# A change to a kernel

A Trainium2 kernel in Tile for eight cores. Each change is traced through the code before it is run; then its result is given, and at the end why.

## The inputs

From the reference program:

~~~python
kernel_name = 'mk_prb_d1_jaxref_r8_8b841f'
~~~

The reference program's inputs, by name, type and shape, before any split over the cores:

~~~text
L0_attn_x: bfloat16 [4, 1024, 128]
L0_attn_W_in: bfloat16 [128, 128]
L0_attn_Kx: bfloat16 [64, 1, 3]
L0_attn_Kz: bfloat16 [64, 1, 3]
L0_attn_W_xproj: bfloat16 [24, 64]
L0_attn_W_dt: bfloat16 [64, 8]
L0_attn_b_dt: bfloat16 [64]
L0_attn_A_log: bfloat16 [64, 8]
L0_attn_D: bfloat16 [64]
L0_attn_W_out: bfloat16 [128, 128]
L0_ffn_w12: bfloat16 [8, 512, 128]
L0_ffn_w3: bfloat16 [8, 128, 256]
L0_ffn_gate_w: bfloat16 [8, 128]
~~~

## The kernel

This version passes the check below. Lines that stand in the diff are not repeated here, as marked.

~~~python
# ... lines 1 to 3 stand in the diff
A = mybir.ActivationFunctionType
OP = mybir.AluOpType
# ... lines 6 to 11 stand in the diff
        "L0_attn_W_dt": ("hbm", None),
        "L0_attn_b_dt": ("hbm",),
        "L0_attn_A_log": ("hbm", None),
        "L0_ffn_w12": (ALL, None, None),
        "L0_ffn_w3": (ALL, None, None),
    }
def _consts():
    c = np.zeros((128, 128 + 64 + 256), np.float32)
    c[:, :128] = np.eye(128)
    for k in range(2):
        for p in range(128):
            c[p, 128 + 32 * k + 16 * k + p // 8] = -1.0
# ... lines 24 to 337 stand in the diff
                nc.scalar.activation(res[b][:], po[b][:].rearrange("p a d -> p (a d)"), A.Copy)
                sem = (s_0, s_1)[b]
                inc = cc.remote_dma_broadcast_einops(rall[b][:], res[b][:], remote_sem=sem, repeat="R p f -> S p R f")
# ... lines 341 to 343 stand in the diff
~~~

## The check

Each version is built for the chip and then run in the instruction-level simulator with its race detector on. The run must end, and the outputs must be finite and agree with the reference within bounds. A version can fail by a data race, a semaphore race, a deadlock, NaN or inf, wrong values, a read of memory that it has not written, or a refusal by the build. The simulator fills memory that was never written with NaN and refuses most reads of bytes that still belong to an earlier tile. Tile gives a tile its slot at its first write; tiles of one tag take their slots in the order in which the code first writes them, while other ready work may be reordered; a deadlock over slots is found when the kernel is built.

## Change 1, to the kernel above

~~~diff
--- before.py
+++ after.py
@@ -1,3 +1,4 @@
+import ml_dtypes
 import numpy as np
 import concourse.bass as bass
 from concourse import mybir
@@ -6,6 +7,8 @@
 BF = mybir.dt.bfloat16
 F32 = mybir.dt.float32
 ALL = ("core_a", "core_b", "hbm")
+LNEXP = "natural_log_exp_and_others"
+SILU = "silu_and_others"
 def input_shard_spec():
     return {
         "L0_attn_x": (("core_a", "core_b"), None, None),
@@ -24,314 +27,325 @@
         for h in range(2):
             for ch in range(16):
                 c[32 * h + 16 * k + ch, 192 + 128 * k + 8 * ch:192 + 128 * k + 8 * ch + 8] = 1.0
-    return c
+    return c.astype(ml_dtypes.bfloat16)
+NXV = 3
+ON_POOL = (0, 1, 2, 3, 4, 5, 8, 11, 14)
+LAG = 2
+Y0, Y1, YO = 3, 7, 15
 def kernel(tc, ins, outs):
     nc = tc.nc
     E = mybir.EngineType
     x = ins["L0_attn_x"]
     out = outs[0]
-    pid_sp = nc.partition_id(engines=[E.SP, E.DVE])
-    half = pid_sp % 2
     cdram = nc.inline_tensor(_consts(), name="consts")
     gscratch = nc.dram_tensor("gscratch", [8, 512], BF)
     with (
         tc.sbuf_pool(name="sb", bufs=1) as sb,
         tc.psum_pool(name="ps", bufs=1) as ps,
+        tc.manual_schedule(engines={E.PE, E.Activation, E.DVE, E.Pool, E.SP}),
     ):
         def T(shape, dt, name):
             return sb.tile(shape, dt, name=name)
         def M(shape, dt, name):
             return ps.tile(shape, dt, name=name, tag="m", bufs=2)
+        def PO(shape, dt, name):
+            return ps.tile(shape, dt, name=name, tag="po", bufs=2)
+        def H(shape, dt, name):
+            return ps.tile(shape, dt, name=name, tag="h", bufs=4)
+        X = T([128, 4, 2, 128], BF, "X")
+        Xo = T([128, 2, 2, 128], BF, "Xo")
+        w12n = T([128, 2, 2, 128], BF, "w12n")
+        w3n = T([128, 256], BF, "w3n")
         cst = T([128, 448], BF, "cst")
-        nc.gpsimd.dma_start(out=cst[:], in_=cdram[:])
+        win = T([128, 128], BF, "win")
+        kk = T([128, 3], BF, "kk")
+        wx0 = T([24, 64], BF, "wx0")
+        al = T([128, 2], BF, "al")
+        bdt = T([64, 1], BF, "bdt")
+        wdtn = T([32, 8], BF, "wdtn")
+        won = T([128, 128], BF, "won")
+        dcb = T([128, 1], BF, "dcb")
+        gwn = T([8, 128], BF, "gwn")
         ident = cst[:, :128]
-        X = T([128, 4, 2, 128], BF, "X")
-        for h in range(2):
-            nc.sync.dma_start(
-                out=X[:, 2 * h:2 * h + 2],
-                in_=x[0, 512 * h:512 * h + 512, :].rearrange("(b p j) d -> p b j d", p=128, j=2),
-            )
-        w12n = T([128, 2, 2, 128], BF, "w12n")
+        def xsrc(h):
+            return x[0, 512 * h:512 * h + 512, :].rearrange("(b p j) d -> p b j d", p=128, j=2)
+        nc.sync.dma_start(out=X[:, 0:2], in_=xsrc(0))
+        nc.scalar.dma_start(out=X[:, 2:4], in_=xsrc(1))
         nc.sync.dma_start(out=w12n[:], in_=ins["L0_ffn_w12"][0].rearrange("(g p j) d -> p g j d", g=2, j=2))
-        w3n = T([128, 256], BF, "w3n")
+        nc.scalar.dma_start(out=cst[:], in_=cdram[:])
         nc.sync.dma_start(out=w3n[:], in_=ins["L0_ffn_w3"][0])
-        Xo = T([128, 2, 2, 128], BF, "Xo")
+        nc.scalar.dma_start(out=win[:], in_=ins["L0_attn_W_in"][:, :])
+        nc.gpsimd.dma_start(out=kk[0:64, :], in_=ins["L0_attn_Kx"][:, 0, :])
+        nc.gpsimd.dma_start(out=kk[64:128, :], in_=ins["L0_attn_Kz"][:, 0, :])
+        nc.scalar.dma_start(out=wx0[:], in_=ins["L0_attn_W_xproj"][:, :])
+        nc.gpsimd.dma_start(out=al[:], in_=ins["L0_attn_A_log"][:, :].flatten().rearrange("(k p) -> p k", k=2))
+        nc.gpsimd.dma_start(out=gwn[:], in_=ins["L0_ffn_gate_w"][:, :])
+        nc.gpsimd.dma_start(out=wdtn[:], in_=ins["L0_attn_W_dt"][:, :])
+        pid = nc.partition_id(engines=[E.SP, E.DVE])
+        half = pid % 2
         nc.sync.dma_start(
             out=Xo[:],
             in_=x[0, bass.ds(half * 512, 512), :].rearrange("(b p j) d -> p b j d", p=128, j=2),
         )
-        al = T([128, 2], BF, "al")
-        nc.scalar.dma_start(out=al[:], in_=ins["L0_attn_A_log"][:, :].flatten().rearrange("(k p) -> p k", k=2))
-        bdt = T([64, 1], BF, "bdt")
+        nc.sync.dma_start(out=won[:], in_=ins["L0_attn_W_out"][:, :])
+        nc.gpsimd.memset(dcb[:], 1.0)
         for h in range(2):
-            nc.scalar.dma_start(out=bdt[32 * h:32 * h + 32, :], in_=ins["L0_attn_b_dt"][:].unsqueeze(1))
-        win = T([128, 128], BF, "win")
-        nc.scalar.dma_start(out=win[:], in_=ins["L0_attn_W_in"][:, :])
-        kk = T([128, 3], BF, "kk")
-        nc.scalar.dma_start(out=kk[0:64, :], in_=ins["L0_attn_Kx"][:, 0, :])
-        nc.scalar.dma_start(out=kk[64:128, :], in_=ins["L0_attn_Kz"][:, 0, :])
-        wx = T([24, 128], BF, "wx")
-        for d in range(2):
-            nc.sync.dma_start(out=wx[:, 64 * d:64 * d + 32], in_=ins["L0_attn_W_xproj"][:, bass.ds(half * 32, 32)])
-            nc.sync.dma_start(out=wx[:, 64 * d + 32:64 * d + 64], in_=ins["L0_attn_W_xproj"][:, bass.ds(32 - half * 32, 32)])
-        wdtn = T([32, 8], BF, "wdtn")
-        nc.scalar.dma_start(out=wdtn[:], in_=ins["L0_attn_W_dt"][:, :])
-        won = T([128, 128], BF, "won")
-        nc.scalar.dma_start(out=won[:], in_=ins["L0_attn_W_out"][:, :])
-        dcb = T([128, 1], BF, "dcb")
-        nc.gpsimd.memset(dcb[:], 1.0)
-        nc.scalar.dma_start(out=dcb[0:64, :], in_=ins["L0_attn_D"][:].unsqueeze(1))
-        gwn = T([8, 128], BF, "gwn")
-        nc.scalar.dma_start(out=gwn[:], in_=ins["L0_ffn_gate_w"][:, :])
+            nc.gpsimd.dma_start(out=bdt[32 * h:32 * h + 32, :], in_=ins["L0_attn_b_dt"][:].unsqueeze(1))
+        nc.gpsimd.dma_start(out=dcb[0:64, :], in_=ins["L0_attn_D"][:].unsqueeze(1))
+        nc.scalar.preload_act_table_set(LNEXP)
         eps = T([128, 1], F32, "eps")
         nc.vector.memset(eps[:], 1e-5)
         xnT = T([128, 1026], BF, "xnT")
         nc.vector.memset(xnT[:, 0:1], 0.0)
         nc.vector.memset(xnT[:, 1025:1026], 0.0)
-        a_abs = T([128, 2], F32, "a_abs")
-        nc.vector.tensor_scalar(a_abs[:], al[:], -1.0, None, op0=OP.mult)
-        nc.vector.tensor_tensor(a_abs[:], al[:], a_abs[:], op=OP.max)
-        a_e = T([128, 2], F32, "a_e")
-        nc.scalar.activation(a_e[:], a_abs[:], A.Exp, scale=-1.0)
-        a_l = T([128, 2], F32, "a_l")
-        nc.scalar.activation(a_l[:], a_e[:], A.Ln, bias=1.0)
-        na = T([128, 2], F32, "na")
-        nc.vector.scalar_tensor_tensor(na[:], al[:], 0.0, a_l[:], op0=OP.max, op1=OP.add)
-        nc.vector.tensor_scalar(na[:], na[:], 1e-4, -1.0, op0=OP.add, op1=OP.mult)
-        bdf = T([64, 1], F32, "bdf")
-        nc.vector.tensor_copy(bdf[:], bdt[:])
-        kf = T([128, 3], F32, "kf")
-        nc.vector.tensor_copy(kf[:], kk[:])
-        wk = T([128, 3, 128], BF, "wk")
-        for k in range(3):
-            nc.vector.tensor_scalar(wk[:, k, :], win[:], kf[:, k:k + 1], None, op0=OP.mult)
-        pw = M([128, 3, 128], BF, "pw")
-        for k in range(3):
-            nc.tensor.transpose(pw[:, k, :], wk[:, k, :], ident)
-        wkT = T([128, 3, 128], BF, "wkT")
-        nc.vector.tensor_copy(wkT[:], pw[:])
-        wkR = T([128, 3, 64], BF, "wkR")
-        nc.vector.tensor_copy(wkR[:, :, 0:32], wkT[:, :, bass.ds(half * 32, 32)])
-        nc.vector.tensor_copy(wkR[:, :, 32:64], wkT[:, :, bass.ds(32 - half * 32, 32)])
-        pxw = M([128, 24], BF, "pxw")
-        nc.tensor.transpose(pxw[:], wx[:], cst[0:24, 0:24])
-        wb = T([128, 16, 8], BF, "wb")
-        wc = T([128, 16, 8], BF, "wc")
-        nc.vector.tensor_copy(wb[:], pxw[:, 8:16].unsqueeze(1).to_broadcast([128, 16, 8]))
-        nc.vector.tensor_copy(wc[:], pxw[:, 16:24].unsqueeze(1).to_broadcast([128, 16, 8]))
-        pdt = M([8, 32], BF, "pdt")
-        nc.tensor.transpose(pdt[:], wdtn[:], cst[0:32, 0:32])
-        wdtT = T([8, 32], BF, "wdtT")
-        nc.vector.tensor_copy(wdtT[:], pdt[:])
-        pmd = M([128, 32], F32, "pmd")
-        nc.tensor.matmul(pmd[:], lhsT=wx[0:8, :], rhs=wdtT[:], start=True, stop=True)
-        wdt = T([128, 32], BF, "wdt")
-        nc.vector.tensor_copy(wdt[:], pmd[:])
-        pwo = M([128, 128], BF, "pwo")
-        nc.tensor.transpose(pwo[:], won[:], ident)
-        dcf = T([128, 1], F32, "dcf")
-        nc.vector.tensor_copy(dcf[:], dcb[:])
-        woD = T([128, 128], BF, "woD")
-        nc.vector.tensor_scalar(woD[:], pwo[:], dcf[:], None, op0=OP.mult)
-        pwy = M([32, 2, 128], BF, "pwy")
-        for h in range(2):
-            nc.tensor.transpose(pwy[:, h, :], won[:, 32 * h:32 * h + 32], ident)
-        woY = T([32, 2, 128], BF, "woY")
-        nc.vector.tensor_copy(woY[:], pwy[:])
-        gm = T([8, 1], F32, "gm")
-        nc.vector.tensor_reduce(gm[:], gwn[:], axis=mybir.AxisListType.X, op=OP.add)
-        nc.vector.tensor_scalar(gm[:], gm[:], 1.0 / 128, None, op0=OP.mult)
-        gwc = T([8, 128], F32, "gwc")
-        nc.vector.tensor_scalar(gwc[:], gwn[:], gm[:], None, op0=OP.subtract)
-        ghl = T([8, 2, 128], BF, "ghl")
-        nc.vector.tensor_copy(ghl[:, 0, :], gwc[:])
-        nc.vector.tensor_tensor(ghl[:, 1, :], gwc[:], ghl[:, 0, :], op=OP.subtract)
-        pgw = M([128, 2, 8], BF, "pgw")
-        for i in range(2):
-            nc.tensor.transpose(pgw[:, i, :], ghl[:, i, :], cst[0:8, 0:8])
-        gwT = T([128, 2, 8], BF, "gwT")
-        nc.vector.tensor_copy(gwT[:], pgw[:])
-        pe1 = M([128, 6, 128], BF, "pe1")
-        for g in range(2):
-            for j in range(2):
-                nc.tensor.transpose(pe1[:, 2 * g + j, :], w12n[:, g, j, :], ident)
-        for j in range(2):
-            nc.tensor.transpose(pe1[:, 4 + j, :], w3n[:, j::2], ident)
-        wsend = T([128, 768], BF, "wsend")
-        nc.scalar.activation(wsend[:], pe1[:].rearrange("p a b -> p (a b)"), A.Copy)
         wall = T([128, 8, 768], BF, "wall")
         ysend = T([32, 1024], BF, "ysend")
-        yall = T([32, 8, 1024], BF, "yall")
+        yall = T([32, 2, 8, 512], BF, "yall")
         res = [T([128, 256], BF, f"res{b}") for b in range(2)]
         rall = [T([128, 8, 256], BF, f"rall{b}") for b in range(2)]
-        st = T([128, 8, 6], F32, "st")
-        rstd = T([128, 8], F32, "rstd")
-        mean = T([128, 8], F32, "mean")
-        xn = T([128, 8, 128], BF, "xn")
-        Xv = X[:].rearrange("p b j d -> p (b j) d")
-        for h in range(2):
-            sl = slice(4 * h, 4 * h + 4)
-            for i in range(4 * h, 4 * h + 4):
+        with tc.collective(replica_groups=[list(range(8))],
+                           shared_outs=[wall[:], yall[:], rall[0][:], rall[1][:]], sems=5) as cc:
+            s_w, s_y0, s_y1, s_0, s_1 = cc.sems
+            kf = T([128, 3], F32, "kf")
+            nc.gpsimd.tensor_copy(kf[:], kk[:])
+            wk = T([128, 3, 128], BF, "wk")
+            for k in range(3):
+                nc.gpsimd.tensor_scalar(wk[:, k, :], win[:], kf[:, k:k + 1], None, op0=OP.mult)
+            pw = M([128, 3, 128], BF, "pw")
+            for k in range(3):
+                nc.tensor.transpose(pw[:, k, :], wk[:, k, :], ident)
+            pe1 = H([128, 6, 128], BF, "pe1")
+            for g in range(2):
+                for j in range(2):
+                    nc.tensor.transpose(pe1[:, 2 * g + j, :], w12n[:, g, j, :], ident)
+            for j in range(2):
+                nc.tensor.transpose(pe1[:, 4 + j, :], w3n[:, j::2], ident)
+            wsend = T([128, 768], BF, "wsend")
+            nc.scalar.activation(wsend[:], pe1[:].rearrange("p a b -> p (a b)"), A.Copy)
+            inc = cc.remote_dma_broadcast_einops(wall[:], wsend[:], remote_sem=s_w, repeat="R p f -> S p R f")
+            cc.wait_inc(s_w, inc, acquire=[wall[:]])
+            st = T([128, 8, 6], F32, "st")
+            rstd = T([128, 8], F32, "rstd")
+            nb = T([128, 8], F32, "nb")
+            m2 = T([128, 8], F32, "m2")
+            d1 = T([128, 8], F32, "d1")
+            q1 = T([128, 8], F32, "q1")
+            lv = T([128, 8], F32, "lv")
+            xn = T([128, 8, 128], BF, "xn")
+            Xv = X[:].rearrange("p b j d -> p (b j) d")
+            for i in range(8):
                 nc.vector.bn_stats(st[:, i, :], Xv[:, i, :])
-            d1 = T([128, 4], F32, f"d1{h}")
-            q1 = T([128, 4], F32, f"q1{h}")
-            nc.vector.tensor_tensor(d1[:], st[:, sl, 1], st[:, sl, 4], op=OP.subtract)
-            nc.vector.tensor_tensor(q1[:], st[:, sl, 2], st[:, sl, 5], op=OP.add)
+            nc.vector.tensor_tensor(d1[:], st[:, :, 1], st[:, :, 4], op=OP.subtract)
+            nc.vector.tensor_tensor(q1[:], st[:, :, 2], st[:, :, 5], op=OP.add)
             nc.vector.tensor_tensor(d1[:], d1[:], d1[:], op=OP.mult)
             nc.vector.scalar_tensor_tensor(q1[:], d1[:], 32.0, q1[:], op0=OP.mult, op1=OP.add)
-            nc.vector.tensor_tensor(mean[:, sl], st[:, sl, 1], st[:, sl, 4], op=OP.add)
-            nc.vector.tensor_scalar(mean[:, sl], mean[:, sl], 0.5, None, op0=OP.mult)
-            lv = T([128, 4], F32, f"lv{h}")
             nc.scalar.activation(lv[:], q1[:], A.Ln, scale=1.0 / 128, bias=eps[:])
-            nc.scalar.activation(rstd[:, sl], lv[:], A.Exp, scale=-0.5)
-            px = M([128, 4, 128], BF, "px")
+            nc.scalar.activation(rstd[:], lv[:], A.Exp, scale=-0.5)
+            nc.vector.tensor_tensor(m2[:], st[:, :, 1], st[:, :, 4], op=OP.add)
+            wxr = T([24, 2, 2, 32], BF, "wxr")
+            nc.vector.tensor_copy(wxr[:, :, 0, :], wx0[:, bass.ds(half * 32, 32)].unsqueeze(1).to_broadcast([24, 2, 32]))
+            nc.vector.tensor_copy(wxr[:, :, 1, :], wx0[:, bass.ds(32 - half * 32, 32)].unsqueeze(1).to_broadcast([24, 2, 32]))
+            wx = wxr[:].rearrange("r a b c -> r (a b c)")
+            nc.vector.scalar_tensor_tensor(nb[:], m2[:], -0.5, rstd[:], op0=OP.mult, op1=OP.mult)
+            px = [H([128, 4, 128], BF, f"px{h}") for h in range(2)]
+            for i in (0, 4, 1, 5, 2, 6, 3, 7):
+                if i in (4, 5, 6):
+                    nc.scalar.activation(xn[:, i, :], Xv[:, i, :], A.Identity, scale=rstd[:, i:i + 1], bias=nb[:, i:i + 1])
+                else:
+                    nc.vector.tensor_scalar(xn[:, i, :], Xv[:, i, :], rstd[:, i:i + 1], nb[:, i:i + 1], op0=OP.mult, op1=OP.add)
+            for i in range(8):
+                nc.tensor.transpose(px[i // 4][:, i % 4, :], xn[:, i, :], ident)
+            wkR = T([128, 3, 64], BF, "wkR")
+            wkT = T([128, 3, 128], BF, "wkT")
+            nc.vector.tensor_copy(wkR[:, :, 0:32], pw[:, :, bass.ds(half * 32, 32)])
+            nc.vector.tensor_copy(wkR[:, :, 32:64], pw[:, :, bass.ds(32 - half * 32, 32)])
+            def xnT_out(h):
+                return xnT[:, 1 + 512 * h:513 + 512 * h].rearrange("q (b p j) -> q b j p", b=2, j=2)
+            nc.scalar.activation(wkT[:], pw[:], A.Copy)
+            nc.vector.tensor_copy(xnT_out(0), px[0][:].rearrange("q (b j) p -> q b j p", b=2))
+            nc.scalar.activation(xnT_out(1), px[1][:].rearrange("q (b j) p -> q b j p", b=2), A.Copy)
+            pr = H([128, 4, 128], BF, "pr")
             for i in range(4):
-                nc.vector.tensor_scalar(
-                    xn[:, 4 * h + i, :], Xv[:, 4 * h + i, :], mean[:, 4 * h + i:4 * h + i + 1],
-                    rstd[:, 4 * h + i:4 * h + i + 1], op0=OP.subtract, op1=OP.mult)
-                nc.tensor.transpose(px[:, i, :], xn[:, 4 * h + i, :], ident)
-            nc.scalar.activation(
-                xnT[:, 1 + 512 * h:513 + 512 * h].rearrange("q (b p j) -> q b j p", b=2, j=2),
-                px[:].rearrange("q (b j) p -> q b j p", b=2), A.Copy)
-        xnTo = T([128, 514], BF, "xnTo")
-        nc.vector.tensor_copy(xnTo[:], xnT[:, bass.ds(half * 512, 514)])
-        xF = T([128, 2, 2, 128], BF, "xF")
-        nc.vector.tensor_copy(xF[:], xnTo[:, 1:513].rearrange("q (b p j) -> q b j p", b=2, j=2))
-        rsto = T([128, 4], F32, "rsto")
-        nc.vector.tensor_copy(rsto[:], rstd[:, bass.ds(half * 4, 4)])
-        pc = M([128, 512], F32, "pc")
-        for h in range(2):
+                nc.tensor.transpose(pr[:, i, :], Xo[:, i // 2, i % 2, :], ident)
+            xr = T([128, 4, 128], BF, "xr")
+            nc.scalar.activation(xr[:], pr[:], A.Copy)
+            nc.scalar.preload_act_table_set(SILU)
+            gm = T([8, 1], F32, "gm")
+            nc.vector.tensor_reduce(gm[:], gwn[:], axis=mybir.AxisListType.X, op=OP.add)
+            gwc = T([8, 128], F32, "gwc")
+            nc.vector.scalar_tensor_tensor(gwc[:], gm[:].to_broadcast([8, 128]), -1.0 / 128, gwn[:], op0=OP.mult, op1=OP.add)
+            ghl = T([8, 2, 128], BF, "ghl")
+            nc.vector.tensor_copy(ghl[:, 0, :], gwc[:])
+            nc.vector.tensor_tensor(ghl[:, 1, :], gwc[:], ghl[:, 0, :], op=OP.subtract)
+            pgw = M([128, 2, 8], BF, "pgw")
+            for i in range(2):
+                nc.tensor.transpose(pgw[:, i, :], ghl[:, i, :], cst[0:8, 0:8])
+            gwT = T([128, 2, 8], BF, "gwT")
+            nc.vector.tensor_copy(gwT[:], pgw[:])
+            pxw = M([128, 24], BF, "pxw")
+            nc.tensor.transpose(pxw[:], wx, cst[0:24, 0:24])
+            wb = T([128, 16, 8], BF, "wb")
+            wc = T([128, 16, 8], BF, "wc")
+            pdt = M([8, 32], BF, "pdt")
+            nc.tensor.transpose(pdt[:], wdtn[:], cst[0:32, 0:32])
+            wdtT = T([8, 32], BF, "wdtT")
+            nc.vector.tensor_copy(wdtT[:], pdt[:])
+            nc.vector.tensor_copy(wb[:], pxw[:, 8:16].unsqueeze(1).to_broadcast([128, 16, 8]))
+            nc.vector.tensor_copy(wc[:], pxw[:, 16:24].unsqueeze(1).to_broadcast([128, 16, 8]))
+            pmd = M([128, 32], F32, "pmd")
+            nc.tensor.matmul(pmd[:], lhsT=wxr[0:8].rearrange("r a b c -> r (a b c)"), rhs=wdtT[:], start=True, stop=True)
+            wdt = T([128, 32], BF, "wdt")
+            nc.vector.tensor_copy(wdt[:], pmd[:])
+            pc = H([128, 512], F32, "pc")
+            for h in range(2):
+                for k in range(3):
+                    nc.tensor.matmul(pc[64 * h:64 * h + 64, :], lhsT=wkR[:, k, :], rhs=xnT[:, 512 * h + k:512 * h + k + 512],
+                                     start=(k == 0), stop=(k == 2))
+            xb = T([128, 512], BF, "xb")
+            nc.scalar.activation(xb[:], pc[:], A.Silu)
+            xe = T([128, 2, 1024], BF, "xe")
+            for k in range(2):
+                for h in range(2):
+                    nc.sync.dma_start(
+                        out=xe[:, k, 512 * h:512 * h + 512],
+                        in_=xb[64 * h + 16 * k:64 * h + 16 * k + 16, :].unsqueeze(1).to_broadcast([16, 8, 512]))
+            pd = PO([64, 512], F32, "pd")
+            for h in range(2):
+                nc.tensor.matmul(pd[32 * h:32 * h + 32, :], lhsT=wdt[64 * h:64 * h + 64, :], rhs=xb[64 * h:64 * h + 64, :],
+                                 start=True, stop=True)
+            xnTo = T([128, 514], BF, "xnTo")
+            nc.vector.tensor_copy(xnTo[:], xnT[:, bass.ds(half * 512, 514)])
+            xF = T([128, 2, 2, 128], BF, "xF")
+            nc.vector.tensor_copy(xF[:], xnTo[:, 1:513].rearrange("q (b p j) -> q b j p", b=2, j=2))
+            rsto = T([128, 4], F32, "rsto")
+            nc.vector.tensor_copy(rsto[:], rstd[:, bass.ds(half * 4, 4)])
+            pg = M([128, 4, 8], F32, "pg")
+            for i in range(4):
+                for q in range(2):
+                    nc.tensor.matmul(pg[:, i, :], lhsT=xr[:, i, :], rhs=gwT[:, q, :], start=(i == 0 and q == 0),
+                                     stop=(i == 3 and q == 1), skip_group_check=True)
+            sc = T([128, 4, 8], F32, "sc")
+            nc.vector.tensor_copy(sc[:], pg[:])
+            top = T([128, 4, 8], F32, "top")
+            for i in range(4):
+                nc.vector.max(top[:, i, :], sc[:, i, :])
+            mid = T([128, 4], F32, "mid")
+            nc.vector.tensor_tensor(mid[:], top[:, :, 0], top[:, :, 1], op=OP.add)
+            th = T([128, 4, 8], F32, "th")
+            nc.vector.scalar_tensor_tensor(th[:], mid[:].unsqueeze(2).to_broadcast([128, 4, 8]), -0.5, sc[:],
+                                           op0=OP.mult, op1=OP.add)
+            nc.vector.tensor_tensor(th[:], th[:], rsto[:].unsqueeze(2).to_broadcast([128, 4, 8]), op=OP.mult)
+            pz = PO([128, 512], F32, "pz")
             for k in range(3):
-                nc.tensor.matmul(pc[64 * h:64 * h + 64, :], lhsT=wkR[:, k, :], rhs=xnT[:, 512 * h + k:512 * h + k + 512],
-                                 start=(k == 0), stop=(k == 2))
-        xb = T([128, 512], BF, "xb")
-        nc.scalar.activation(xb[:], pc[:], A.Silu)
-        xe = T([128, 2, 1024], BF, "xe")
-        for k in range(2):
+                nc.tensor.matmul(pz[:], lhsT=wkT[:, k, :], rhs=xnTo[:, k:k + 512], start=(k == 0), stop=(k == 2))
+            nc.scalar.activation(th[:], th[:], A.Tanh)
+            be = T([128, 1024], BF, "be")
+            ce = T([128, 1024], BF, "ce")
+            pbs = {}
+            for n, w in (("b", wb), ("c", wc)):
+                for h in range(2):
+                    pb = H([128, 512], F32, "pb")
+                    nc.tensor.matmul(pb[:], lhsT=w[64 * h:64 * h + 64].rearrange("q c s -> q (c s)"), rhs=xb[64 * h:64 * h + 64, :],
+                                     start=True, stop=True)
+                    nc.scalar.activation((be if n == "b" else ce)[:, 512 * h:512 * h + 512], pb[:], A.Tanh)
+            mk = T([128, 4, 8], F32, "mk")
+            nc.vector.tensor_tensor(mk[:], sc[:], top[:, :, 1:2].to_broadcast([128, 4, 8]), op=OP.is_ge)
+            gt = T([128, 4, 8], BF, "gt")
+            nc.vector.scalar_tensor_tensor(gt[:], th[:], 1.0, mk[:], op0=OP.add, op1=OP.mult)
+            xz = T([128, 512], BF, "xz")
+            nc.scalar.activation(xz[:], pz[:], A.Silu)
+            pgt = M([8, 4, 128], BF, "pgt")
+            for i in range(4):
+                nc.tensor.transpose(pgt[:, i, :], gt[:, i, :], ident)
+            gtT = T([8, 512], BF, "gtT")
+            nc.scalar.activation(gtT[:], pgt[:].rearrange("e i p -> e (i p)"), A.Copy, scale=0.5)
+            nc.sync.dma_start(out=gscratch[:, :], in_=gtT[:])
+            gbc = T([128, 8, 512], BF, "gbc")
+            for i in range(2):
+                nc.sync.dma_start(
+                    out=gbc[:, 4 * i:4 * i + 4],
+                    in_=gscratch[4 * i:4 * i + 4, :].unsqueeze(0).to_broadcast([128, 4, 512]))
+            nc.scalar.preload_act_table_set(LNEXP)
+            bdf = T([64, 1], F32, "bdf")
+            nc.gpsimd.tensor_copy(bdf[:], bdt[:])
+            a_abs = T([128, 2], F32, "a_abs")
+            nc.scalar.activation(a_abs[:], al[:], A.Abs)
+            a_e = T([128, 2], F32, "a_e")
+            nc.scalar.activation(a_e[:], a_abs[:], A.Exp, scale=-1.0)
+            a_l = T([128, 2], F32, "a_l")
+            nc.scalar.activation(a_l[:], a_e[:], A.Ln, bias=1.0)
+            na = T([128, 2], F32, "na")
+            nc.vector.scalar_tensor_tensor(na[:], al[:], 0.0, a_l[:], op0=OP.max, op1=OP.add)
+            nc.vector.tensor_scalar(na[:], na[:], 1e-4, -1.0, op0=OP.add, op1=OP.mult)
+            et = T([64, 512], F32, "et")
+            nc.scalar.activation(et[:], pd[:], A.Exp, bias=bdf[:])
+            nc.vector.tensor_scalar(et[:], et[:], float(np.expm1(1e-4)), float(np.expm1(1.0)), op0=OP.max, op1=OP.min)
+            delta = T([64, 512], BF, "delta")
+            nc.scalar.activation(delta[:], et[:], A.Ln, bias=1.0)
+            dcf = T([128, 1], F32, "dcf")
+            nc.gpsimd.tensor_copy(dcf[:], dcb[:])
+            pwo = M([128, 128], BF, "pwo")
+            nc.tensor.transpose(pwo[:], won[:], ident)
+            pwy = M([32, 2, 128], BF, "pwy")
             for h in range(2):
-                nc.sync.dma_start(
-                    out=xe[:, k, 512 * h:512 * h + 512],
-                    in_=xb[64 * h + 16 * k:64 * h + 16 * k + 16, :].unsqueeze(1).to_broadcast([16, 8, 512]))
-        pz = M([128, 512], F32, "pz")
-        for k in range(3):
-            nc.tensor.matmul(pz[:], lhsT=wkT[:, k, :], rhs=xnTo[:, k:k + 512], start=(k == 0), stop=(k == 2))
-        xz = T([128, 512], BF, "xz")
-        nc.scalar.activation(xz[:], pz[:], A.Silu)
-        be = T([128, 1024], BF, "be")
-        ce = T([128, 1024], BF, "ce")
-        for dst, w in ((be, wb), (ce, wc)):
-            for h in range(2):
-                pb = M([128, 512], F32, "pb")
-                nc.tensor.matmul(pb[:], lhsT=w[64 * h:64 * h + 64].rearrange("q c s -> q (c s)"), rhs=xb[64 * h:64 * h + 64, :],
-                                 start=True, stop=True)
-                nc.scalar.activation(dst[:, 512 * h:512 * h + 512], pb[:], A.Tanh)
-        pd = M([64, 512], F32, "pd")
-        for h in range(2):
-            nc.tensor.matmul(pd[32 * h:32 * h + 32, :], lhsT=wdt[64 * h:64 * h + 64, :], rhs=xb[64 * h:64 * h + 64, :],
-                             start=True, stop=True)
-        et = T([64, 512], F32, "et")
-        nc.scalar.activation(et[:], pd[:], A.Exp, bias=bdf[:])
-        nc.vector.tensor_scalar(et[:], et[:], float(np.expm1(1e-4)), float(np.expm1(1.0)), op0=OP.max, op1=OP.min)
-        delta = T([64, 512], BF, "delta")
-        nc.scalar.activation(delta[:], et[:], A.Ln, bias=1.0)
-        pr = M([128, 4, 128], BF, "pr")
-        for i in range(4):
-            nc.tensor.transpose(pr[:, i, :], Xo[:, i // 2, i % 2, :], ident)
-        xr = T([128, 4, 128], BF, "xr")
-        nc.scalar.activation(xr[:], pr[:], A.Copy)
-        pg = M([128, 4, 8], F32, "pg")
-        for i in range(4):
-            for q in range(2):
-                nc.tensor.matmul(pg[:, i, :], lhsT=xr[:, i, :], rhs=gwT[:, q, :], start=(i == 0 and q == 0),
-                                 stop=(i == 3 and q == 1), skip_group_check=True)
-        sc = T([128, 4, 8], F32, "sc")
-        nc.vector.tensor_copy(sc[:], pg[:])
-        top = T([128, 4, 8], F32, "top")
-        for i in range(4):
-            nc.vector.max(top[:, i, :], sc[:, i, :])
-        mid = T([128, 4], F32, "mid")
-        nc.vector.tensor_tensor(mid[:], top[:, :, 0], top[:, :, 1], op=OP.add)
-        th = T([128, 4, 8], F32, "th")
-        nc.vector.scalar_tensor_tensor(th[:], mid[:].unsqueeze(2).to_broadcast([128, 4, 8]), -0.5, sc[:],
-                                       op0=OP.mult, op1=OP.add)
-        nc.vector.tensor_tensor(th[:], th[:], rsto[:].unsqueeze(2).to_broadcast([128, 4, 8]), op=OP.mult)
-        nc.scalar.activation(th[:], th[:], A.Tanh)
-        mk = T([128, 4, 8], F32, "mk")
-        nc.vector.tensor_tensor(mk[:], sc[:], top[:, :, 1:2].to_broadcast([128, 4, 8]), op=OP.is_ge)
-        gt = T([128, 32], BF, "gt")
-        nc.vector.scalar_tensor_tensor(gt[:].rearrange("p (a b) -> p a b", a=4), th[:], 1.0, mk[:], op0=OP.add, op1=OP.mult)
-        pgt = M([32, 128], BF, "pgt")
-        nc.tensor.transpose(pgt[:], gt[:], ident)
-        gtT = T([32, 128], BF, "gtT")
-        nc.scalar.activation(gtT[:], pgt[:], A.Copy, scale=0.5)
-        for i in range(4):
-            nc.sync.dma_start(out=gscratch[:, 128 * i:128 * i + 128], in_=gtT[8 * i:8 * i + 8, :])
-        gbc = T([128, 8, 512], BF, "gbc")
-        for i in range(2):
-            nc.sync.dma_start(
-                out=gbc[:, 4 * i:4 * i + 4],
-                in_=gscratch[4 * i:4 * i + 4, :].unsqueeze(0).to_broadcast([128, 4, 512]))
-        with tc.collective(replica_groups=[list(range(8))],
-                           shared_outs=[wall[:], yall[:], rall[0][:], rall[1][:]], sems=4) as cc:
-            s_w, s_y, s_0, s_1 = cc.sems
-            inc = cc.remote_dma_broadcast_einops(wall[:], wsend[:], remote_sem=s_w, repeat="R p f -> S p R f")
-            cc.wait_inc(s_w, inc, acquire=[wall[:]])
+                nc.tensor.transpose(pwy[:, h, :], won[:, 32 * h:32 * h + 32], ident)
+            woD = T([128, 128], BF, "woD")
+            nc.vector.tensor_scalar(woD[:], pwo[:], dcf[:], None, op0=OP.mult)
+            woY = T([32, 2, 128], BF, "woY")
+            nc.vector.tensor_copy(woY[:], pwy[:])
             q = T([128, 2, 1024], BF, "q")
             dec = T([128, 2, 1024], F32, "dec")
             u = T([128, 2, 1024], BF, "u")
             drv = T([128, 2, 1024], F32, "drv")
             ss = T([128, 2, 1024], BF, "ss")
-            for k in range(2):
-                for h in range(2):
-                    s = slice(512 * h, 512 * h + 512)
-                    pq = M([128, 512], F32, "pq")
-                    nc.tensor.matmul(pq[:], lhsT=cst[32 * h:32 * h + 32, 192 + 128 * k:320 + 128 * k],
-                                     rhs=delta[32 * h:32 * h + 32, :], start=True, stop=True)
-                    nc.scalar.activation(dec[:, k, s], pq[:], A.Exp, scale=na[:, k:k + 1])
-                    nc.vector.tensor_scalar(dec[:, k, s], dec[:, k, s], 1e-4, None, op0=OP.max)
-                    nc.vector.tensor_tensor(u[:, k, s], xe[:, k, s], be[:, s], op=OP.mult)
-                    nc.vector.scalar_tensor_tensor(drv[:, k, s], dec[:, k, s], 1.0, u[:, k, s], op0=OP.subtract, op1=OP.mult)
-                    init = 0.0 if h == 0 else ss[:, k, 511:512]
-                    nc.vector.tensor_tensor_scan(ss[:, k, s], dec[:, k, s], drv[:, k, s], init, op0=OP.mult, op1=OP.add)
-                    nc.vector.tensor_tensor(q[:, k, s], ss[:, k, s], ce[:, s], op=OP.mult)
-            for h in range(2):
+            xg = T([128, 8, 512], BF, "xg")
+            xFf = xF[:].rearrange("q b j p -> q (b j p)")
+            steps = [(0, 0), (1, 0), (0, 1), (1, 1)]
+            for k, h in steps:
+                s = slice(512 * h, 512 * h + 512)
+                nc.vector.tensor_tensor(u[:, k, s], xe[:, k, s], be[:, s], op=OP.mult)
+            for e in range(NXV):
+                nc.vector.tensor_tensor(xg[:, e, :], xFf, gbc[:, e, :], op=OP.mult)
+            for e in range(NXV, 8):
+                nc.gpsimd.tensor_tensor(xg[:, e, :], xFf, gbc[:, e, :], op=OP.mult)
+            for k, h in steps:
+                s = slice(512 * h, 512 * h + 512)
+                pq = H([128, 512], F32, "pq")
+                nc.tensor.matmul(pq[:], lhsT=cst[32 * h:32 * h + 32, 192 + 128 * k:320 + 128 * k],
+                                 rhs=delta[32 * h:32 * h + 32, :], start=True, stop=True)
+                nc.scalar.activation(dec[:, k, s], pq[:], A.Exp, scale=na[:, k:k + 1])
+            nc.scalar.preload_act_table_set(SILU)
+            for k, h in steps:
+                s = slice(512 * h, 512 * h + 512)
+                nc.vector.tensor_scalar(dec[:, k, s], dec[:, k, s], 1e-4, None, op0=OP.max)
+                nc.vector.scalar_tensor_tensor(drv[:, k, s], dec[:, k, s], 1.0, u[:, k, s], op0=OP.subtract, op1=OP.mult)
+                init = 0.0 if h == 0 else ss[:, k, 511:512]
+                nc.vector.tensor_tensor_scan(ss[:, k, s], dec[:, k, s], drv[:, k, s], init, op0=OP.mult, op1=OP.add)
+                nc.vector.tensor_tensor(q[:, k, s], ss[:, k, s], ce[:, s], op=OP.mult)
+            def send_y(h):
                 py = M([32, 512], F32, "py")
                 for k in range(2):
                     nc.tensor.matmul(py[:], lhsT=cst[:, 128 + 32 * k:160 + 32 * k], rhs=q[:, k, 512 * h:512 * h + 512],
                                      start=(k == 0), stop=(k == 1))
                 nc.scalar.activation(ysend[:, 512 * h:512 * h + 512], py[:], A.Copy)
-            inc = cc.remote_dma_broadcast_einops(yall[:], ysend[:], remote_sem=s_y, repeat="R c t -> S c R t")
-            cc.wait_inc(s_y, inc, acquire=[yall[:]])
-            yo = T([32, 2, 512], BF, "yo")
-            yflat = yall[:].rearrange("c r t -> c (r t)")
-            for h in range(2):
-                nc.vector.tensor_copy(yo[:, h, :], yflat[:, bass.ds((pid_sp // 2) * 2048 + h * 1024 + half * 512, 512)])
-            po = [ps.tile([128, 2, 128], F32, name=f"po{b}") for b in range(2)]
-            xg = T([128, 8, 512], BF, "xg")
+                sem = (s_y0, s_y1)[h]
+                inc = cc.remote_dma_broadcast_einops(yall[:, h], ysend[:, 512 * h:512 * h + 512], remote_sem=sem,
+                                                     repeat="R c t -> S c R t")
+                cc.wait_inc(sem, inc, acquire=[yall[:, h]])
+            po = [PO([128, 2, 128], F32, f"po{b}") for b in range(2)]
             for b in range(2):
                 nc.tensor.matmul(po[b][:].rearrange("p a d -> p (a d)"), lhsT=ident, rhs=Xo[:, b].rearrange("p j d -> p (j d)"),
                                  start=True, stop=False, skip_group_check=True)
-                for e in range(8):
-                    if b == 0:
-                        nc.vector.tensor_tensor(xg[:, e, :], xF[:].rearrange("q b j p -> q (b j p)"), gbc[:, e, :], op=OP.mult)
-                    h1 = ps.tile([128, 2, 256], F32, name="h1", tag="h1", bufs=2)
-                    h2 = ps.tile([128, 2, 256], F32, name="h2", tag="h2", bufs=2)
-                    for c in range(2):
-                        nc.tensor.matmul(h1[:, c, :], lhsT=wall[:, e, 128 * c:128 * c + 128],
-                                         rhs=xF[:, b].rearrange("q j p -> q (j p)"), start=(c == 0), stop=(c == 1), skip_group_check=True)
-                    for c in range(2):
-                        nc.tensor.matmul(h2[:, c, :], lhsT=wall[:, e, 256 + 128 * c:384 + 128 * c],
-                                         rhs=xg[:, e, 256 * b:256 * b + 256], start=(c == 0), stop=(c == 1), skip_group_check=True)
-                    sl1 = sb.tile([128, 2, 256], BF, name="sl1", tag="sl1", bufs=4)
-                    nc.scalar.activation(sl1[:], h1[:], A.Silu)
-                    hid = sb.tile([128, 2, 256], BF, name="hid", tag="hid", bufs=3)
-                    nc.vector.tensor_tensor(hid[:], h2[:], sl1[:], op=OP.mult)
-                    for j in range(2):
-                        for c in range(2):
-                            nc.tensor.matmul(po[b][:, j, :], lhsT=hid[:, c, 128 * j:128 * j + 128],
-                                             rhs=wall[:, e, 512 + 128 * c:640 + 128 * c], start=False, stop=False, skip_group_check=True)
                 for j in range(2):
-                    nc.tensor.matmul(po[b][:, j, :], lhsT=xz[:, 256 * b + j:256 * b + 256:2], rhs=woD[:], start=False, stop=False, skip_group_check=True)
+                    nc.tensor.matmul(po[b][:, j, :], lhsT=xz[:, 256 * b + j:256 * b + 256:2], rhs=woD[:], start=False, stop=False,
+                                     skip_group_check=True)
+            yo = T([32, 2, 512], BF, "yo")
+            def get_y():
+                yf = yall[:].rearrange("c h r t -> c (h r t)")
+                for h in range(2):
+                    nc.vector.tensor_copy(yo[:, h, :], yf[:, bass.ds(half * 4096 + (pid // 2) * 1024 + h * 512, 512)])
+            def add_y(b):
+                for j in range(2):
                     for h in range(2):
                         nc.tensor.matmul(po[b][:, j, :], lhsT=yo[:, h, 256 * b + j:256 * b + 256:2], rhs=woY[:, h, :],
                                          start=False, stop=(j == 1 and h == 1), skip_group_check=True)
@@ -341,3 +355,44 @@
                 cc.wait_inc(sem, inc, acquire=[rall[b][:]])
                 ov = out[:, :, :].rearrange("g (h b p j) d -> b p (g h) (j d)", h=2, b=2, j=2)
                 nc.sync.dma_start(out=ov[b], in_=rall[b][:])
+            units = [(b, e) for b in range(2) for e in range(8)]
+            hids = {}
+            def up(i):
+                b, e = units[i]
+                h1 = H([128, 2, 256], F32, "h1")
+                h2 = H([128, 2, 256], F32, "h2")
+                for c in range(2):
+                    nc.tensor.matmul(h1[:, c, :], lhsT=wall[:, e, 128 * c:128 * c + 128],
+                                     rhs=xF[:, b].rearrange("q j p -> q (j p)"), start=(c == 0), stop=(c == 1), skip_group_check=True)
+                for c in range(2):
+                    nc.tensor.matmul(h2[:, c, :], lhsT=wall[:, e, 256 + 128 * c:384 + 128 * c],
+                                     rhs=xg[:, e, 256 * b:256 * b + 256], start=(c == 0), stop=(c == 1), skip_group_check=True)
+                sl1 = sb.tile([128, 2, 256], BF, name="sl1", tag="sl1", bufs=8)
+                nc.scalar.activation(sl1[:], h1[:], A.Silu)
+                hid = sb.tile([128, 2, 256], BF, name="hid", tag="hid", bufs=6)
+                hids[i] = hid
+                if i in ON_POOL:
+                    h2s = sb.tile([128, 2, 256], BF, name="h2s", tag="h2s", bufs=4)
+                    nc.scalar.activation(h2s[:], h2[:], A.Copy)
+                    nc.gpsimd.tensor_tensor(hid[:], h2s[:], sl1[:], op=OP.mult)
+                else:
+                    nc.vector.tensor_tensor(hid[:], h2[:], sl1[:], op=OP.mult)
+            def down(i):
+                b, e = units[i]
+                for j in range(2):
+                    for c in range(2):
+                        nc.tensor.matmul(po[b][:, j, :], lhsT=hids[i][:, c, 128 * j:128 * j + 128],
+                                         rhs=wall[:, e, 512 + 128 * c:640 + 128 * c], start=False, stop=False, skip_group_check=True)
+            for i in range(16 + LAG):
+                if i < 16:
+                    up(i)
+                if i >= LAG:
+                    down(i - LAG)
+                if i == Y0:
+                    send_y(0)
+                if i == Y1:
+                    send_y(1)
+                if i == YO:
+                    get_y()
+                    add_y(0)
+            add_y(1)
~~~

### Trace

1. Hunks in order.
 - Imports gain `ml_dtypes`. `LNEXP` and `SILU` name two activation table sets, and `_consts()` returns bfloat16.
 - `tc.manual_schedule` fixes program order on all five engines. PSUM tags become `m` 2, `po` 2, `h` 4.
 - Loads move among the SP, ACT and Pool queues. `wx0` [24,64] replaces the dynamic loads of `wx`, and `wxr` is built from it on DVE.
 - The collective opens early with 5 semaphores, and `wsend` goes out first.
 - Normalisation becomes scale and bias. The gate transpose becomes [8,4,128].
 - `yall` becomes [32,2,8,512], sent in halves on `s_y0` and `s_y1`.
 - The expert loop is pipelined with `LAG = 2`, and some `hid` products go to Pool.

2. PSUM space: 2+2+4 slots of one bank is 8 banks, exactly the 8 per partition. The largest tiles are `pe1`, 6·128·2 = 1536 B, and the [128,512] fp32 tiles, 2048 B. Every tile fits one bank.

3. Tag `m`, order of first writes on PE: pw, pgw, pxw, pdt, pmd, pg, pgt, pwo, pwy, py, py.
 - pxw needs pw released, by two DVE `wkR` copies and the ACT `wkT`. All three stand before any consumer of pxw on their engines.
 - pdt needs `gwT`, which DVE issues before `wdtT`.
 - pmd needs `wdtT`, which DVE issues before `wdt`. The matmul's own operand is the same `wdtT`.
 - pg needs `wb` and `wc`, pgt needs `wdt`, pwo needs `sc`, pwy needs `gtT`, and the py tiles need `woD` and `woY`.
 Each release precedes, on its own engine, anything that depends on the new tile, so no cycle forms here.

4. Tag `h`: pe1(0), px0(1), px1(2), pr(3), pc(0), four pb (1,2,3,0), four pq (1,2,3,0), then h1 and h2 pairs.
 - pc waits for `wsend`, early on ACT. The fourth pb waits for `xb`, which ACT runs before the `be` Tanh calls.
 - Unit 0's h1 and h2 wait for the first two `dec` Exps, before the loop on ACT.
 - In the middle, `up(6)` reuses unit 4's slots, released by `sl1` and `h2s` on ACT. `up(8)` can reuse the slots of unit 6's h1 and unit 7's h1, both released by `sl1` on ACT.
 PE never needs a release that sits behind its own later work.

5. Tag `po`: pd, pz, po0, po1. pd is released by `et`, pz by `xz`. On PE both identity matmuls follow pq, which already needed `delta`. ACT issues `xz`, then `et`, with no dependence on po. This closes.

6. Can the ACT and DVE orders lock against each other? ACT `th` Tanh needs DVE `th`, which needs `sc` from pg. PE issues pg before pz and pb, and pg needs `xr` and `gwT`, both earlier. DVE `na` needs `a_l`, ahead of `et` on ACT. The DVE clamp on `et` then feeds `delta`. DVE `woD` needs pwo, issued after pgt. The lists advance together.

7. Tag `hid` has 6 slots, first written by both Pool and DVE. hid 6 (DVE) reuses hid 0's slot, released by `down(0)` at i=2. hid 15 reuses hid 9's, released by `down(9)` at i=11. Both come on PE before the `up` feeding the new tile. `h2s`, 4 slots, is consumed by Pool at once. `sl1` has 8.

8. Sends: at `Y0` = 3 PE runs up(3), down(1), then py from `q`. Units 0 to 5 use Pool, so DVE can finish the scans without holding PE. At i=7 the second half goes. Which engine carries `wait_inc` is not shown. Were it Pool, hid 0..3 stand before the first send and each core sends before it waits, so no cross-core cycle follows. Each half has its own semaphore and region, `yall[:, h]`, and the `ysend` halves are disjoint.

9. Index of `get_y`: per partition `yall` is (h r t), with strides 4096, 512 and 1. The offset `half * 4096 + (pid // 2) * 1024 + h * 512` gives time half `half` and rank 2·(pid//2)+h. The old `2048 + 1024 + 512` formula named the same rank and half. For pid 7: 4096+3072+512 = 7680, and the end 8192 is the row's length. `pid` covers SP and DVE, and the copy is on DVE.

10. Operands. `wxr` axes are (d, part, 32), so column 64d+32·part matches the old `wx`. `wkR` reads PSUM bf16 on DVE at even offsets; the Trainium skill's PSUM page allows reads at element alignment. Pool touches only SBUF: `h2s` exists because GpSimd cannot reach PSUM. `cst` no longer casts, and so may use ACT's queue; the cast restriction to GpSimd is in the skill's DMA page. The constants 0, ±1 are exact in bf16.

11. Values. `nb` = m2·(−0.5)·rstd, and xn = x·rstd + nb equals (x−mean)·rstd. `gwc` = gwn − sum/128. `gtT` [8,512] has column 128i+p, matching the four old writes into `gscratch`. `a_abs` by Abs equals the old max. The gate threshold chain is unchanged.

12. Is accumulation in po intact after reordering? The identity matmul with `start=True` spans all 256 columns of its tile, in its own bank. All later ones use `start=False`. `down(7)` runs at i=9, before `add_y(0)` at 15, and `down(15)` at i=17 precedes `add_y(1)`. No other group shares these banks.

13. Unwritten bytes: `dcb` is memset before its partial load, both `bdt` halves and both `kk` halves are loaded, and the `xnT` edge columns are zeroed. `half` is defined before its first use in `Xo`. xn 4, 5, 6 come from ACT, the others from DVE, so all eight exist before transposes.

14. Tables: Tanh under `SILU` and Abs under `LNEXP` depend on set contents not fully listed. The skill says the compiler back end puts a load before every activation that needs one, so a miss would cost time rather than values.

15. Weighing: no fault emerged. The riskiest new access is the half-wise `yall` exchange read by `get_y`; `cc.wait_inc(sem, inc, acquire=[yall[:, h]])` closes it. Remaining doubt lies in fixed order combined with the collective's hidden waits. A pass is forecast.

Verdict before the run: it passes the check (chance of passing: 80 in 100).

### Result

The version passed the check.

## Why change 1 passed

A near version was refused by the build:

~~~text
AssertionError: tensor_tensor on nc.gpsimd: max with in0 dt.bfloat16, in1 dt.float32 and out dt.float32 has no Pool-engine datapath: with a floating-point out the Pool engine runs only pow, or add, subtract and mult on floating-point inputs (neuron-cc: NCC_IBIR766 "the Pool engine only supports pow/add/subtract/mult for float TensorTensor", or NCC_IXCG966 / NCC_IXCG083 when in0 is a 32- or 64-bit integer); use nc.vector.tensor_tensor
~~~

From that version to this one:

~~~diff
--- before.py
+++ after.py
@@ -270,6 +270,5 @@
             nc.gpsimd.tensor_copy(bdf[:], bdt[:])
             a_abs = T([128, 2], F32, "a_abs")
-            nc.gpsimd.tensor_scalar(a_abs[:], al[:], -1.0, None, op0=OP.mult)
-            nc.gpsimd.tensor_tensor(a_abs[:], al[:], a_abs[:], op=OP.max)
+            nc.scalar.activation(a_abs[:], al[:], A.Abs)
             a_e = T([128, 2], F32, "a_e")
             nc.scalar.activation(a_e[:], a_abs[:], A.Exp, scale=-1.0)
~~~

The easiest break is the arithmetic moved to Pool. The deciding rule comes from the near version's message: with a floating-point output, Pool's tensor_tensor runs only pow, or add, subtract and mult on floating-point inputs.

Before the change the maximum in `a_abs` ran on DVE, where the message sends it. The near version had moved it to Pool as `nc.gpsimd.tensor_tensor(a_abs[:], al[:], a_abs[:], op=OP.max)` and was refused. The passing version writes `nc.scalar.activation(a_abs[:], al[:], A.Abs)`, which forms the same absolute value on ACT.

The Pool tensor_tensor calls left are products with `op=OP.mult`: `xg` for e from `NXV`, and `hid` for the units in `ON_POOL`. Their operands are bf16 tiles in SBUF. `nc.scalar.activation(h2s[:], h2[:], A.Copy)` first carries `h2` out of PSUM, which Pool cannot reach.

The y exchange holds by another line. `cc.wait_inc(sem, inc, acquire=[yall[:, h]])` executes nothing by default; it makes this core's later read in `get_y` wait for the count of each half. Whether other reorderings of these queues would pass is not run.

On a chip. No chip run of this version is shown, and a pass in the simulator leaves that open.

The trace in hindsight. The forecast was right. Steps 3 to 7 carried it. Step 10 checked that "Pool touches only SBUF" but not which operations Pool runs, the rule that refused the near version. Step 14 is false where it says "Abs under `LNEXP` depend on set contents not fully listed": the Trainium skill's ScalarE page lists abs among the functions in every set. Step 8 guessed with "Were it Pool": by default `wait_inc` executes nothing and holds no engine. Its "without holding PE" is true only of the `hid` products: the `py` matmuls read `q`, so PE, in fixed order, waits there for that half's scans. The pass settles step 15's doubt about fixed order and hidden waits for the build and the simulator.

To carry over. When elementwise work moves to Pool, check each call's operation and dtypes as well as its memory: by the message, a floating-point tensor_tensor there runs only pow, add, subtract or mult, so a tensor_tensor max must go elsewhere.
